# A change to a kernel

A Trainium2 kernel in Tile for eight cores. Each change is traced through the code before it is run; then its result is given, and at the end why.

## The inputs

From the reference program:

~~~python
kernel_name = 'mk_decoder_preln_d1_seqx_r8_2789e7'
~~~

The reference program's inputs, by name, type and shape, before any split over the cores:

~~~text
x: bfloat16 [32, 56, 128]
ctx_1024: bfloat16 [32, 1500, 128]
L0_attn_Wq: bfloat16 [128, 128]
L0_attn_Wk: bfloat16 [128, 128]
L0_attn_Wv: bfloat16 [128, 128]
L0_attn_Wo: bfloat16 [128, 128]
L0_xattn_wq: bfloat16 [128, 128]
L0_xattn_bq: bfloat16 [128]
L0_xattn_wk: bfloat16 [128, 128]
L0_xattn_bk: bfloat16 [128]
L0_xattn_wv: bfloat16 [128, 128]
L0_xattn_bv: bfloat16 [128]
L0_xattn_wo: bfloat16 [128, 128]
L0_xattn_bo: bfloat16 [128]
L0_ffn_w_router: bfloat16 [8, 128]
L0_ffn_w_gate: bfloat16 [256, 128]
L0_ffn_w_down: bfloat16 [8, 128, 256]
~~~

## The kernel

This version passes the check below. Parts that the changes do not touch are left out, as marked.

~~~python
import numpy as np
import ml_dtypes
import concourse.bass as bass
from concourse import mybir
F32 = mybir.dt.float32
BF16 = mybir.dt.bfloat16
F16 = mybir.dt.float16
ALU = mybir.AluOpType
AF = mybir.ActivationFunctionType
AX = mybir.AxisListType
ENG = mybir.EngineType
D = 128
H = 16
T = 56
S = 1500
NB = 4
KT = 12
GAMMA = 256.0
EPS = 1e-5
CAP = 280.0
# ... lines 21 to 27 stand in the diff
def _xpos(length):
    base = (np.arange(0, 8, 2, dtype=np.float32) + np.float32(3.2)) / np.float32(11.2)
    min_pos = -length // 2
    max_pos = length + min_pos
    power = np.arange(min_pos, max_pos, dtype=np.float32) / np.float32(128)
    scale = base[None, :].astype(np.float64) ** power[:, None].astype(np.float64)
    inv_freq = 1.0 / 10000.0 ** (np.arange(4, dtype=np.float64) / 4)
    ang = np.arange(length, dtype=np.float64)[:, None] * inv_freq[None, :]
    return np.sin(ang), np.cos(ang), scale
def _tables():
    p = np.arange(128)
    pair = (p % 8) // 2
    sin, cos, scale = _xpos(S)
    kc = (cos / scale).T[pair] / GAMMA
    ks = (sin / scale).T[pair] / GAMMA
    ktab = np.stack([kc, ks], axis=1).astype(np.float32)
    sin, cos, scale = _xpos(T)
    f = GAMMA * 8.0 ** -0.5
# ... lines 46 to 53 stand in the diff
        rot[2 * i, 2 * i + 1] = -1.0
        rot[2 * i + 1, 2 * i] = 1.0
# ... lines 56 to 62 stand in the diff
    odd = (p // 8) % 2
    hsel = np.stack([odd == 0, odd == 1], axis=1).astype(np.float32)
    sh = np.full((128, 1), -SHIFT)
    ffc = np.concatenate([eye, m32, valid, m4s, hsel, sh], axis=1).astype(np.float32)
    rank = np.zeros((8, 8), np.float32)
    for r in range(8):
        rank[r, :r] = 1.0
    return ktab, qtab, bfc, ffc, rank
def kernel(tc, ins, outs):
    nc = tc.nc
    x, ctx, out = ins["x"], ins["ctx_1024"], outs[0]
    ktab_d, qtab_d, bfc_d, ffc_d, rank_d = [
        nc.inline_tensor(a, name="const_%d" % i) for i, a in enumerate(_tables())
    ]
    with (
        tc.sbuf_pool(name="const", bufs=1) as cp,
        tc.sbuf_pool(name="work", bufs=2) as wp,
        tc.psum_pool(name="psum", bufs=1) as pp,
    ):
        def small():
            return pp.tile([128, 512], F32, name="mm", tag="mm", bufs=1)
        def obank():
            return pp.tile([128, 512], F32, name="ob", tag="ob", bufs=1)
        nc.scalar.preload_act_table_set("natural_log_exp_and_others")
        xt = cp.tile([128, 2, D], BF16, name="xt")
        epsc = cp.tile([128, 1], F32, name="epsc")
        xf = x.rearrange("b t d -> (b t) d")
        nc.vector.memset(epsc[:], EPS)
# ... lines 91 to 103 stand in the diff
        wrn = cp.tile([8, D], BF16, name="wrn")
        wgn = cp.tile([128, 2, D], BF16, name="wgn")
        wdn = cp.tile([128, 8, 256], BF16, name="wdn")
        rankw = cp.tile([128, 8], F32, name="rankw")
        def ctx_load(i):
            nc.sync.dma_start_transpose(out=ctxT[:, cuts[i]:cuts[i + 1]], in_=cflat[cuts[i]:cuts[i + 1], :])
        with tc.manual_schedule(engines={ENG.SP, ENG.Pool}):
            nc.sync.dma_start(out=xt[0:64, 0, :], in_=xf[0:64, :])
            nc.scalar.dma_start(out=xt[64:128, 0, :], in_=xf[56:120, :])
            nc.scalar.dma_start(out=bfc[:, 0:256], in_=bfc_d[:, 0:256])
            nc.sync.dma_start(out=bfc[:, 256:], in_=bfc_d[:, 256:])
            for i in (0, 1, 2, 5):
                nc.gpsimd.dma_start(out=wn[:, i, :], in_=ins[names[i]][:, :])
            nc.gpsimd.dma_start(out=bcol[:, 1:2], in_=ins["L0_xattn_bk"].rearrange("(p o) -> p o", o=1))
            nc.scalar.dma_start(out=ffc[:], in_=ffc_d[:, :])
# ... lines 119 to 137 stand in the diff
            pid = nc.sync.partition_id()
            nc.sync.dma_start(out=rankw[:], in_=rank_d[bass.ds(pid, 1), :].broadcast_to((128, 8)))
        e32 = ffc[:, 0:128]
        m32 = ffc[:, 128:130]
        valid = ffc[:, 130:131]
        m4s = ffc[:, 131:135]
        hsel = ffc[:, 135:137]
        shift = ffc[:, 137:138]
        ebf = bfc[:, 0:128]
        erot = bfc[:, 0:256]
        rotT = bfc[:, 128:256]
# ... lines 149 to 163 stand in the diff
        HW = W4 // 2
        PT = [[cp.tile([128, HW + 16], BF16, name="pt%d_%d" % (i, h)) for h in range(2)] for i in range(NPT)]
# ... lines 166 to 172 stand in the diff
        rx = cp.tile([112, NB, 8], F32, name="rx")
        for t in vself:
            nc.vector.memset(t[:, :, 16:17], 1.0)
        for t in PS:
            for h in range(2):
                nc.vector.memset(t[h][:, HW // 2:], 0.0)
        for t in PT:
            for h in range(2):
                nc.vector.memset(t[h][:, HW:], 0.0)
        for t in AT:
            nc.vector.memset(t[:], 0.0)
        for t in mx:
            nc.vector.memset(t[:], 0.0)
        for t in vaug:
            nc.vector.memset(t[:, :, :, 16:17], 1.0)
        def ln_stats(src, nm):
            st = wp.tile([128, 6], F32, name="st" + nm)
            mv = wp.tile([128, 2], F32, name="mv" + nm)
            rs = wp.tile([128, 1], F32, name="rs" + nm)
            nc.vector.bn_stats(st[:], src)
            nc.vector.bn_aggr(mv[:], st[:])
            nc.scalar.activation(rs[:], mv[:, 1:2], AF.Ln, bias=epsc[:])
            nc.scalar.activation(rs[:], rs[:], AF.Exp, scale=-0.5)
            return mv, rs
        def ln_apply(src, dst, mr):
            nc.vector.tensor_scalar(dst, src, mr[0][:, 0:1], mr[1][:], ALU.subtract, ALU.mult)
        def layernorm(src, dst, nm):
            ln_apply(src, dst, ln_stats(src, nm))
        def fin_norm(ob, n, rec, nm, A=None):
            op = ob[:, 0:136 * n].rearrange("p (n a c) -> p n a c", n=n, a=8)
            nc.vector.reciprocal(rec, op[0:112, :, :, 16])
            if A is None:
                A = wp.tile([112, n, 128], F16, name="A" + nm)[:]
            nc.vector.tensor_tensor(
                A.rearrange("p n (a c) -> p n a c", a=8),
                op[0:112, :, :, 0:16],
                rec.unsqueeze(3).broadcast_to((112, n, 8, 16)),
                ALU.mult,
            )
            return A
        def self_norm(op2, i):
            op = op2[:, :, 0:136].rearrange("p n (a c) -> p n a c", a=8)
            rec = rself[:, 2 * i:2 * i + 2, :]
            nc.vector.reciprocal(rec, op[0:112, :, :, 16])
            A = wp.tile([112, 2, 128], F16, name="As")
            nc.vector.tensor_tensor(
                A[:].rearrange("p n (a c) -> p n a c", a=8),
                op[0:112, :, :, 0:16],
                rec.unsqueeze(3).broadcast_to((112, 2, 8, 16)),
                ALU.mult,
            )
            return A
        def fin_tr(ob, A, n, at):
            tp = ob[:, 272:272 + 112 * n]
            for i in range(n):
                nc.tensor.matmul(tp[:, 112 * i:112 * (i + 1)], lhsT=A[:, i, :], rhs=ebf[0:112, 0:112], start=True, stop=True)
            nc.vector.tensor_copy(at[:, 0:n, 0:112], tp.rearrange("p (n c) -> p n c", n=n))
        def fin_wo(ob, n, at, w, b0):
            for i in range(n):
                po = 64 * ((b0 + i) % 2)
# ... lines 233 to 257 stand in the diff
            made.add((b, "m"))
            tp = small()
            nc.tensor.matmul(tp[:, 0:112], lhsT=mx[b % 2][:].rearrange("p a b -> p (a b)"), rhs=ebf[0:112, 0:112], start=True, stop=True)
            nc.vector.tensor_tensor(
                M2[b % 2][:],
                tp[:, 0:112].unsqueeze(1).broadcast_to((128, 2, 112)),
                m32[:].unsqueeze(2).broadcast_to((128, 2, 112)),
# ... lines 265 to 278 stand in the diff
            nc.vector.tensor_reduce(mx[b % 2][:, g, 0:2], ps[0:112, 0:2 * TAIL].rearrange("p (j s) -> p j s", j=2), AX.X, ALU.max, negate=True)
        xn = cp.tile([128, 2, D], F16, name="xn")
        xnT = [cp.tile([128, 128], F16, name="xnT%d" % i) for i in range(2)]
        skT = [cp.tile([128, 128], F16, name="skT%d" % i) for i in range(2)]
        sq = [cp.tile([128, 2, 4, T], F16, name="sq%d" % i) for i in range(2)]
        xnq = cp.tile([128, 2, D], F16, name="xnq")
        xqT = [cp.tile([128, 128], F16, name="xqT%d" % i) for i in range(2)]
        def self_t(i, ps):
            nc.tensor.matmul(ps[:, 0:128], lhsT=xn[:, i, :], rhs=ebf, start=True, stop=True)
            nc.vector.tensor_copy(xnT[i][:], ps[:, 0:128])
        def self_qkv(i, ps):
            nc.tensor.matmul(ps[:, 0:128], lhsT=wT[:, 0, :], rhs=xnT[i][:], start=True, stop=True)
            nc.tensor.matmul(ps[:, 128:256], lhsT=wT[:, 1, :], rhs=xnT[i][:], start=True, stop=True)
            nc.tensor.matmul(ps[:, 256:384], lhsT=xnT[i][:], rhs=wT[:, 2, :], start=True, stop=True)
            nc.vector.tensor_tensor(
                sq[i][:],
                ps[:, 0:128].rearrange("p (b t) -> p b t", b=2)[:, :, 0:T].unsqueeze(2).broadcast_to((128, 2, 4, T)),
                m4s.unsqueeze(1).unsqueeze(3).broadcast_to((128, 2, 4, T)),
                ALU.mult,
            )
            nc.scalar.copy(skT[i][:], ps[:, 128:256])
            nc.scalar.copy(vself[i][:, :, 0:16], ps[:, 256:384].rearrange("p (a c) -> p a c", a=8))
        def self_mask(pss):
            for g in range(4):
                nc.tensor.matmul(pss[g // 2][:, g % 2, 0:224], lhsT=ebf, rhs=cneg, start=True, stop=False, skip_group_check=True)
        def self_scores(i, pss):
            for bb in range(2):
                for g in range(4):
                    nc.tensor.matmul(
                        pss[g // 2][64 * bb:64 * bb + 64, g % 2, 0:224],
                        lhsT=skT[i][32 * g:32 * g + 32, 64 * bb:64 * bb + 64],
                        rhs=sq[i][32 * g:32 * g + 32, bb, :, :].rearrange("p a b -> p (a b)"),
                        start=False, stop=True, skip_group_check=True,
                    )
            for hf in range(2):
                nc.scalar.activation(
                    PS[i][hf][:, 0:448].rearrange("p (g c) -> p g c", g=2),
                    pss[hf][:, :, 0:224],
                    AF.Exp, bias=shift,
                )
        def self_pv(i, bb, op):
            r = slice(64 * bb, 64 * bb + 64)
            for hp in range(8):
                c0 = (hp % 4) * 112
                nc.tensor.matmul(op[:, hp * 17:hp * 17 + 17], lhsT=PS[i][hp // 4][r, c0:c0 + 128], rhs=vself[i][r, hp, :], start=True, stop=True)
        def self_res(i, ob):
            nc.vector.tensor_tensor(xres[:, i, :], xt[:, i, :], ob[:, 0:128], ALU.add)
        def cross_t(i, ps):
            nc.tensor.matmul(ps[:, 0:128], lhsT=xnq[:, i, :], rhs=ebf, start=True, stop=True)
            nc.vector.tensor_copy(xqT[i][:], ps[:, 0:128])
# ... lines 329 to 430 stand in the diff
        def moe_weights(k):
            ps = small()
            if k == 0:
                nc.tensor.matmul(ps[:, 256:264], lhsT=wrn[:], rhs=ebf[0:8, 0:8], start=True, stop=True)
                for c in range(2):
                    nc.tensor.matmul(ps[:, c * 128:(c + 1) * 128], lhsT=wgn[:, c, :], rhs=ebf, start=True, stop=True)
                nc.vector.tensor_copy(wrT[:], ps[:, 256:264])
                nc.vector.tensor_copy(wgT[:].rearrange("p a b -> p (a b)"), ps[:, 0:256])
            else:
                c, eh = (k - 1) // 2, (k - 1) % 2
                for e in range(4):
                    nc.tensor.matmul(ps[:, e * 128:(e + 1) * 128], lhsT=wdn[:, eh * 4 + e, c * 128:(c + 1) * 128], rhs=ebf, start=True, stop=True)
                nc.vector.tensor_copy(wdT[:, c, eh * 4:eh * 4 + 4, :].rearrange("p a b -> p (a b)"), ps[:])
        mask = cp.tile([128, 2, 8], BF16, name="mask")
        oh = cp.tile([128, 2, 2, 8], F32, name="oh")
        og = cp.tile([128, 2, 2, 8], F32, name="og")
        g12 = cp.tile([128, 2, 2], F32, name="g12")
        sume = cp.tile([128, 2], F32, name="sume")
        U = cp.tile([128, 2, 2, D], F32, name="U")
        lim = cp.tile([128, 2, 8], F32, name="lim")
        xn2 = cp.tile([128, 2, D], F32, name="xn2")
        x32 = cp.tile([128, 2, 128], F32, name="x32")
        x16 = cp.tile([128, 2, 128], F16, name="x16")
        lg = cp.tile([128, 2, 8], F32, name="lg")
        m8 = cp.tile([128, 2, 8], F32, name="m8")
        hid = cp.tile([128, 2, 256], BF16, name="hid")
        def moe_in(i):
            layernorm(xres[:, i, :], xn2[:, i, :], "c")
        def moe_t(i):
            ps = small()
# ... lines 461 to 463 left out
        def moe_route(i, alloc):
            ps = alloc()
# ... lines 466 to 468 left out
            nc.vector.tensor_scalar(mask[:, i, :], lg[:, i, :], m8[:, i, 1:2], valid, ALU.is_ge, ALU.mult)
        def moe_hid(i, alloc):
            ps = alloc()
            for c in range(2):
                nc.tensor.matmul(ps[:, c * 128:(c + 1) * 128], lhsT=wgT[:, c, :], rhs=x16[:, i, :], start=True, stop=True)
            th = wp.tile([128, 256], F32, name="th")
            nc.scalar.activation(th[:], ps[:, 0:256], AF.Exp, scale=-1.0)
            nc.scalar.activation(th[:], th[:], AF.Ln, bias=1.0)
            nc.scalar.activation(th[:], th[:], AF.Exp, scale=-1.0)
            nc.vector.tensor_tensor(hid[:, i, :], th[:], ps[:, 0:256], ALU.mult)
        def moe_gate(i):
            for j in range(2):
                nc.gpsimd.tensor_scalar(oh[:, i, j, :], lg[:, i, :], m8[:, i, j:j + 1], None, ALU.is_equal)
            nm = wp.tile([128, 1], F32, name="nm")
            nc.gpsimd.tensor_scalar(nm[:], m8[:, i, 0:1], -1.0, None, ALU.mult)
            ex = wp.tile([128, 8], F32, name="ex")
            nc.scalar.activation(ex[:], lg[:, i, :], AF.Exp, bias=nm[:], accum_out=sume[:, i:i + 1])
            nc.scalar.activation(g12[:, i, :], m8[:, i, 0:2], AF.Exp, bias=nm[:])
            nc.gpsimd.tensor_tensor(og[:, i, :, :], oh[:, i, :, :], g12[:, i, :].unsqueeze(2).broadcast_to((128, 2, 8)), ALU.mult)
        def down_mm(i, n, ps):
            for c in range(2):
                nc.tensor.matmul(ps, lhsT=hid[:, i, c * 128:(c + 1) * 128], rhs=wdT[:, c, n * 4:n * 4 + 4, :].rearrange("p a b -> p (a b)"), start=(c == 0), stop=(c == 1))
        def select(i, n, ps):
            for e in range(4 * n, 4 * n + 4):
                y = ps[:, (e % 4) * 128:(e % 4 + 1) * 128]
                for j in range(2):
                    if e == 0:
                        nc.vector.tensor_scalar_mul(U[:, i, j, :], y, oh[:, i, j, 0:1])
                    else:
                        nc.vector.scalar_tensor_tensor(U[:, i, j, :], y, oh[:, i, j, e:e + 1], U[:, i, j, :], ALU.mult, ALU.add)
        def moe_down(i, n):
            ps = small()
            down_mm(i, n, ps[:])
            select(i, n, ps[:])
        with tc.psum_pool(name="main", bufs=1, reuse_waits="tile") as mp:
            def big():
                return mp.tile([128, 2, 512], F32, name="sc", tag="sc", bufs=3)
# ... lines 506 to 520 stand in the diff
                        sl[hf][:, :, 0:448].rearrange("p g (j c) -> p g j c", j=2),
                        AF.Exp,
                    )
            obs = {}
            def pvmm(n):
                b, jp = n // 6, n % 6
                if jp == 0:
                    obs[b] = obank()
                op = obs[b]
                for jj in range(2):
                    kt = 2 * jp + jj
                    for hp in range(8):
                        c0 = jj * 448 + (hp % 4) * 112
                        nc.tensor.matmul(op[:, hp * 17:hp * 17 + 17], lhsT=PT[n % NPT][hp // 4][:, c0:c0 + 128], rhs=vaug[b][:, kt, hp, :], start=(kt == 0 and hp == 0), stop=(kt == KT - 1), skip_group_check=True)
            def fin_b(b, A):
                fin_tr(obs[b], A, 1, AT[b % 2])
            def fin_c(b):
# ... lines 538 to 556 stand in the diff
            def late1():
                ps = small()
                self_pv(1, 1, ps)
                A = wp.tile([112, 2, 128], F16, name="As")
                fin_norm(ob1[0], 1, rself[:, 2:3, :], "s", A[:, 0:1, :])
                fin_norm(ps, 1, rself[:, 3:4, :], "s", A[:, 1:2, :])
                ob1.append(A)
            def late2():
                fin_tr(ob1[0], ob1[1], 2, AT[1])
            def late3():
                fin_wo(ob1[0], 2, AT[1], 0, 0)
                self_res(1, ob1[0])
            def late4():
                layernorm(xres[:, 1, :], xnq[:, 1, :], "b")
                nc.gpsimd.tensor_tensor(xres[:, 1, :], xres[:, 1, :], cbias[:], ALU.add)
            def late5():
                cross_t(1, small())
# ... lines 574 to 588 stand in the diff
                if queue:
# ... lines 590 to 596 stand in the diff
                    if n + 1 < 24:
# ... lines 598 to 604 stand in the diff
                        pop()
                        late3()
                        late4()
                        pop()
                    elif jp == 0:
                        fin_b(b - 1, A)
                        pop()
                        fin_c(b - 1)
                        pop()
                    else:
                        pop()
                        if n == 2:
                            pvmm(0)
                        if jp == 1 or n == 2:
# ... lines 619 to 626 stand in the diff
                    pop()
                fin_b(3, A)
                fin_c(3)
            moe_in(1)
            moe_t(1)
            moe_route(1, small)
            pc_ = obank()
            nc.tensor.matmul(pc_[:, 16:24], lhsT=ones, rhs=mask[:, 0, :], start=True, stop=False)
            nc.tensor.matmul(pc_[:, 16:24], lhsT=ones, rhs=mask[:, 1, :], start=False, stop=True)
            tot = cp.tile([128, 8], F32, name="tot")
            nc.vector.tensor_copy(tot[:], pc_[:, 16:24])
            every = cp.tile([128, 8, 8], F32, name="every")
            groups = [list(range(8))]
            with tc.collective(replica_groups=groups, shared_outs=[every[:]], sems=1) as cc:
                inc = cc.remote_dma_broadcast_einops(every[:], tot[:], remote_sem=cc.sems[0], repeat="R p f -> S p R f")
                cc.wait_inc(cc.sems[0], inc, acquire=[every[:]])
            moe_hid(1, lambda: big()[:, 0, :])
            moe_gate(1)
            pc2 = small()
            nc.tensor.matmul(pc2[:, 0:8], lhsT=tri, rhs=mask[:, 0, :], start=True, stop=True)
            nc.tensor.matmul(pc2[:, 8:16], lhsT=ones, rhs=mask[:, 0, :], start=True, stop=False)
            nc.tensor.matmul(pc2[:, 8:16], lhsT=tri, rhs=mask[:, 1, :], start=False, stop=True)
            nc.vector.tensor_scalar(lim[:].rearrange("p a b -> p (a b)"), pc2[:, 0:16], -1.0, CAP, ALU.mult, ALU.add)
            yp = big()
# ... lines 651 to 655 left out
            nc.gpsimd.tensor_scalar(se[:], sume[:], 1e-6, None, ALU.mult)
            ew = wp.tile([128, 8, 8], F32, name="ew")
            nc.vector.tensor_tensor(ew[:], every[:], rankw[:].unsqueeze(2).broadcast_to((128, 8, 8)), ALU.mult)
            off = wp.tile([128, 8], F32, name="off")
            nc.vector.tensor_reduce(off[:], ew[:].rearrange("p r e -> p e r"), AX.X, ALU.add)
            keep = wp.tile([128, 2, 8], F32, name="keep")
            nc.vector.tensor_tensor(keep[:], lim[:], off[:].unsqueeze(1).broadcast_to((128, 2, 8)), ALU.is_ge)
            kk = wp.tile([128, 2, 2, 8], F32, name="kk")
            nc.vector.tensor_tensor(kk[:], og[:], keep[:].unsqueeze(2).broadcast_to((128, 2, 2, 8)), ALU.mult)
            kd = wp.tile([128, 2, 2], F32, name="kd")
            nc.vector.tensor_reduce(kd[:], kk[:], AX.X, ALU.add)
            sg = wp.tile([128, 2], F32, name="sg")
            nc.vector.tensor_tensor(sg[:], kd[:, :, 0], kd[:, :, 1], ALU.add)
            nc.vector.tensor_tensor(sg[:], sg[:], se[:], ALU.add)
            nc.vector.reciprocal(sg[:], sg[:])
            nc.vector.tensor_tensor(kd[:], kd[:], sg[:].unsqueeze(2).broadcast_to((128, 2, 2)), ALU.mult)
            ob = cp.tile([128, 2, D], BF16, name="ob_out")
            for i in range(2):
                nc.vector.scalar_tensor_tensor(xres[:, i, :], U[:, i, 0, :], kd[:, i, 0:1], xres[:, i, :], ALU.mult, ALU.add)
            for i in range(2):
                nc.vector.scalar_tensor_tensor(ob[:, i, :], U[:, i, 1, :], kd[:, i, 1:2], xres[:, i, :], ALU.mult, ALU.add)
            oall = cp.tile([128, 8, 2 * D], BF16, name="oall")
            obf = ob[:].rearrange("p a b -> p (a b)")
            with tc.collective(replica_groups=groups, shared_outs=[oall[:]], sems=1) as cc:
                inc = cc.remote_dma_broadcast_einops(oall[:], obf, remote_sem=cc.sems[0], repeat="R p f -> S p R f")
                cc.wait_inc(cc.sems[0], inc, acquire=[oall[:]])
            dst = out.rearrange("(r i b) t d -> b t (r i) d", r=8, i=2, b=2)
            for b2, eng in ((0, nc.sync), (1, nc.scalar)):
                eng.dma_start(out=dst[b2], in_=oall[64 * b2:64 * b2 + T, :, :].rearrange("p r (i d) -> p (r i) d", i=2))
~~~

## The check

Each version is built for the chip and then run in the instruction-level simulator with its race detector on. The run must end, and the outputs must be finite and agree with the reference within bounds. A version can fail by a data race, a semaphore race, a deadlock, NaN or inf, wrong values, a read of memory that it has not written, or a refusal by the build. The simulator fills memory that was never written with NaN and refuses most reads of bytes that still belong to an earlier tile. Tile gives a tile its slot at its first write; tiles of one tag take their slots in the order in which the code first writes them, while other ready work may be reordered; a deadlock over slots is found when the kernel is built.

## Change 1, to the kernel above

~~~diff
--- before.py
+++ after.py
@@ -21,7 +21,7 @@
 TAIL = 160
 SHIFT = 7.0
 W4 = 2 * H * T
-CH = [(i * 256, min(256, S - i * 256)) for i in range(6)]
+CH = [(i * 512, min(512, S - i * 512)) for i in range(3)]
 def input_shard_spec():
     ax = ("core_a", "core_b", "hbm")
     return {"x": (ax, None, None), "ctx_1024": (ax, None, None)}
@@ -46,8 +46,7 @@
     qc = (cos * scale).T[pair] * f
     qs = (sin * scale).T[pair] * f
     m4 = ((p[:, None] // 8) % 4 == np.arange(4)[None, :]).astype(np.float64)
-    qtab = np.stack([m4[:, :, None] * qc[:, None, :], m4[:, :, None] * qs[:, None, :]], axis=1)
-    qtab = qtab.astype(np.float32)
+    qtab = np.stack([np.stack([qc, qs], axis=1), np.stack([qs, -qc], axis=1)], axis=1).astype(np.float32)
     eye = np.eye(128)
     rot = np.zeros((128, 128))
     for i in range(64):
@@ -56,7 +55,7 @@
     tri = (p[:, None] <= p[None, :]).astype(np.float64)
     cneg = np.where((p % 64)[:, None] <= np.arange(T)[None, :], 0.0, -30000.0)
     cneg = np.tile(cneg, (1, 4))
-    bfc = np.concatenate([eye, rot.T, tri, np.ones((128, 128)), cneg], axis=1).astype(ml_dtypes.bfloat16)
+    bfc = np.concatenate([eye, rot.T, tri, np.ones((128, 128)), cneg, m4], axis=1).astype(ml_dtypes.bfloat16)
     m32 = np.stack([p % 32 == 0, p % 32 == 1], axis=1).astype(np.float32)
     valid = ((p % 64) < 56).astype(np.float32)[:, None]
     m4s = m4 / np.sqrt(8.0)
@@ -91,13 +90,13 @@
         nc.vector.memset(xt[96:128, 1, :], 0.0)
         wn = cp.tile([128, 8, D], BF16, name="wn")
         names = ["L0_attn_Wq", "L0_attn_Wk", "L0_attn_Wv", "L0_attn_Wo", "L0_xattn_wq", "L0_xattn_wk", "L0_xattn_wv", "L0_xattn_wo"]
-        bfc = cp.tile([128, 512 + 4 * T], BF16, name="bfc")
+        bfc = cp.tile([128, 516 + 4 * T], BF16, name="bfc")
         ffc = cp.tile([128, 138], F32, name="ffc")
         ctxT = cp.tile([128, NB * S], BF16, name="ctxT")
         cflat = ctx.rearrange("b s d -> (b s) d")
         cuts = [0, 1504, 3008, 4512, 6000]
         ktab = cp.tile([128, 2, S], F32, name="ktab")
-        qtab = cp.tile([128, 2, 4, T], F32, name="qtab")
+        qtab = cp.tile([128, 2, 2, T], F32, name="qtab")
         bcol = cp.tile([128, 4], BF16, name="bcol")
         nc.vector.memset(bcol[:, 3:4], 0.0)
         brow = cp.tile([1, D], BF16, name="brow")
@@ -119,19 +118,18 @@
             nc.scalar.dma_start(out=xt[0:64, 1, :], in_=xf[112:176, :])
             ctx_load(0)
             nc.sync.dma_start(out=xt[64:120, 1, :], in_=xf[168:224, :])
-            nc.sync.dma_start(out=ktab[:, :, 1280:S], in_=ktab_d[:, :, 1280:S])
+            nc.sync.dma_start(out=ktab[:, :, 1024:S], in_=ktab_d[:, :, 1024:S])
             for i in (6, 3, 7, 4):
                 nc.gpsimd.dma_start(out=wn[:, i, :], in_=ins[names[i]][:, :])
             nc.gpsimd.dma_start(out=bcol[:, 0:1], in_=ins["L0_xattn_bq"].rearrange("(p o) -> p o", o=1))
             nc.gpsimd.dma_start(out=bcol[:, 2:3], in_=ins["L0_xattn_bv"].rearrange("(p o) -> p o", o=1))
             nc.gpsimd.dma_start(out=brow[:], in_=ins["L0_xattn_bo"].rearrange("(o p) -> o p", o=1))
-            nc.sync.dma_start(out=ktab[:, :, 0:256], in_=ktab_d[:, :, 0:256])
+            nc.sync.dma_start(out=ktab[:, :, 0:512], in_=ktab_d[:, :, 0:512])
             nc.sync.dma_start(out=qtab[:], in_=qtab_d[:, :, :, :])
             ctx_load(1)
-            nc.sync.dma_start(out=ktab[:, :, 256:768], in_=ktab_d[:, :, 256:768])
+            nc.sync.dma_start(out=ktab[:, :, 512:1024], in_=ktab_d[:, :, 512:1024])
             ctx_load(2)
             ctx_load(3)
-            nc.sync.dma_start(out=ktab[:, :, 768:1280], in_=ktab_d[:, :, 768:1280])
             nc.sync.dma_start(out=wrn[:], in_=ins["L0_ffn_w_router"][:, :])
             nc.sync.dma_start(out=wgn[:], in_=ins["L0_ffn_w_gate"].rearrange("(c p) d -> p c d", p=128))
             nc.sync.dma_start(out=wdn[:], in_=ins["L0_ffn_w_down"].rearrange("e p h -> p e h"))
@@ -149,15 +147,18 @@
         tri = bfc[:, 256:384]
         ones = bfc[:, 384:512]
         cneg = bfc[:, 512:736]
+        m4b = bfc[:, 736:740]
         wT = cp.tile([128, 3, D], BF16, name="wT")
         wos = [[cp.tile([128, D], BF16, name="wos%d%d" % (w, h)) for h in range(2)] for w in range(2)]
-        xw = cp.tile([128, 5, D], BF16, name="xw")
+        xw = cp.tile([128, 2, D], BF16, name="xw")
+        wkT = cp.tile([128, D], BF16, name="wkT")
+        wvT = cp.tile([128, D], BF16, name="wvT")
         woT = cp.tile([128, D], BF16, name="woT")
         biasq = cp.tile([128, 2], F32, name="biasq")
         biask = cp.tile([128, 2], F32, name="biask")
         bvb = cp.tile([128, D], BF16, name="bvb")
         cbias = cp.tile([128, D], F32, name="cbias")
-        kT = cp.tile([128, NB, S], F16, name="kT")
+        kT = [[cp.tile([128, S], F16, name="kT%d_%d" % (b, j)) for j in range(2)] for b in range(NB)]
         vaug = [cp.tile([128, KT, 8, 17], F16, name="vaug%d" % b) for b in range(NB)]
         vself = [cp.tile([128, 8, 17], F16, name="vself%d" % i) for i in range(2)]
         NPT = 5
@@ -166,7 +167,7 @@
         PS = [[cp.tile([128, HW // 2 + 16], F16, name="ps%d_%d" % (i, h)) for h in range(2)] for i in range(2)]
         mx = [cp.tile([112, 4, 32], BF16, name="mx%d" % i) for i in range(2)]
         M2 = [cp.tile([128, 2, 112], BF16, name="m2_%d" % i) for i in range(2)]
-        qbd = [cp.tile([128, 4, T], F16, name="qbd%d" % b) for b in range(NB)]
+        qbd = [cp.tile([128, 2, 4, T], F16, name="qbd%d" % b) for b in range(NB)]
         AT = [cp.tile([128, 2, 128], F16, name="at%d" % i) for i in range(2)]
         xres = cp.tile([128, 2, D], F32, name="xres")
         rself = cp.tile([112, NB, 8], F32, name="rself")
@@ -233,25 +234,30 @@
                 for h2 in range(2):
                     nc.tensor.matmul(ob[po:po + 64, 0:128], lhsT=at[:, i, 56 * h2:56 * h2 + 64], rhs=wos[w][h2][:], start=(h2 == 0), stop=(h2 == 1))
         made = set()
-        def kproj_chunk(b, c):
+        def kproj_chunk(b, c, alloc=None, act=False, pool=True):
             made.add((b, c))
             c0, n = CH[c]
-            ps = small()
-            nc.tensor.matmul(ps[:, 0:n], lhsT=xw[:, 2, :], rhs=ctxT[:, b * S + c0:b * S + c0 + n], start=True, stop=True)
-            nc.tensor.matmul(ps[:, 256:256 + n], lhsT=xw[:, 3, :], rhs=ctxT[:, b * S + c0:b * S + c0 + n], start=True, stop=True)
-            t1 = wp.tile([128, 256], F32, name="kt1", bufs=4)
-            t2 = wp.tile([128, 256], F32, name="kt2", bufs=4)
-            nc.vector.scalar_tensor_tensor(t1[:, 0:n], ps[:, 0:n], biask[:, 0:1], ktab[:, 0, c0:c0 + n], ALU.add, ALU.mult)
-            nc.vector.scalar_tensor_tensor(t2[:, 0:n], ps[:, 256:256 + n], biask[:, 1:2], ktab[:, 1, c0:c0 + n], ALU.add, ALU.mult)
-            nc.gpsimd.tensor_tensor(kT[:, b, c0:c0 + n], t1[:, 0:n], t2[:, 0:n], ALU.add)
+            ps = (alloc or small)()
+            nc.tensor.matmul(ps[:, 0:n], lhsT=wkT[:], rhs=ctxT[:, b * S + c0:b * S + c0 + n], start=True, stop=True)
+            if not pool:
+                for j in range(2):
+                    nc.vector.scalar_tensor_tensor(kT[b][j][:, c0:c0 + n], ps[:, 0:n], biask[:, 0:1], ktab[:, j, c0:c0 + n], ALU.add, ALU.mult)
+                return
+            kt = wp.tile([128, 512], F32, name="kt", bufs=6)
+            if act:
+                nc.scalar.activation(kt[:, 0:n], ps[:, 0:n], AF.Identity, bias=biask[:, 0:1])
+            else:
+                nc.vector.tensor_scalar_add(kt[:, 0:n], ps[:, 0:n], biask[:, 0:1])
+            for j in range(2):
+                nc.gpsimd.tensor_tensor(kT[b][j][:, c0:c0 + n], kt[:, 0:n], ktab[:, j, c0:c0 + n], ALU.mult)
         def key0(kt):
             return kt * 128 if kt < KT - 1 else S - 128
-        def vproj_chunk(b, q, alloc):
+        def vproj_chunk(b, q, alloc, eng=None):
             ps = alloc()
             for j in range(4):
                 k0 = b * S + key0(q * 4 + j)
-                nc.tensor.matmul(ps[:, j * 128:(j + 1) * 128], lhsT=ctxT[:, k0:k0 + 128], rhs=xw[:, 4, :], start=True, stop=True)
-            nc.scalar.copy(vaug[b][:, q * 4:q * 4 + 4, :, 0:16], ps[:].rearrange("p (j a c) -> p j a c", j=4, a=8))
+                nc.tensor.matmul(ps[:, j * 128:(j + 1) * 128], lhsT=ctxT[:, k0:k0 + 128], rhs=wvT[:], start=True, stop=True)
+            (eng or nc.scalar.copy)(vaug[b][:, q * 4:q * 4 + 4, :, 0:16], ps[:].rearrange("p (j a c) -> p j a c", j=4, a=8))
             if q == 2:
                 nc.gpsimd.memset(vaug[b][0:36, KT - 1, :, :], 0.0)
         def m2_build(b):
@@ -265,14 +271,14 @@
                 ALU.mult,
             )
         def standin_mm(b, g, ps):
-            q = qbd[b][:].rearrange("p a t -> p (a t)")
             for j in range(2):
-                nc.tensor.matmul(
-                    ps[0:112, j * TAIL:(j + 1) * TAIL],
-                    lhsT=q[32 * g:32 * g + 32, j * 112:(j + 1) * 112],
-                    rhs=kT[32 * g:32 * g + 32, b, S - TAIL:S],
-                    start=True, stop=True,
-                )
+                for r in range(2):
+                    nc.tensor.matmul(
+                        ps[0:112, j * TAIL:(j + 1) * TAIL],
+                        lhsT=qbd[b][32 * g:32 * g + 32, r, 2 * j:2 * j + 2, :].rearrange("p a t -> p (a t)"),
+                        rhs=kT[b][r][32 * g:32 * g + 32, S - TAIL:S],
+                        start=(r == 0), stop=(r == 1),
+                    )
         def standin_piece(b, g):
             ps = small()
             standin_mm(b, g, ps[:])
@@ -329,102 +335,108 @@
         def cross_mm(i, ps):
             nc.tensor.matmul(ps[:, 0:128], lhsT=xw[:, 0, :], rhs=xqT[i][:], start=True, stop=True)
             nc.tensor.matmul(ps[:, 128:256], lhsT=xw[:, 1, :], rhs=xqT[i][:], start=True, stop=True)
-        def cross_rot(b, ps, eng):
+        def cross_rot(b, ps):
             bb = b % 2
-            t1 = wp.tile([128, 4, T], F32, name="qt1")
-            t2 = wp.tile([128, 4, T], F32, name="qt2")
-            for j, t in enumerate((t1, t2)):
-                src = ps[:, j * 128 + bb * 64:j * 128 + bb * 64 + T].unsqueeze(1).broadcast_to((128, 4, T))
+            ts = [wp.tile([128, 2, T], F32, name="qt%d" % j) for j in range(2)]
+            for j, t in enumerate(ts):
+                src = ps[:, j * 128 + bb * 64:j * 128 + bb * 64 + T].unsqueeze(1).broadcast_to((128, 2, T))
                 nc.vector.scalar_tensor_tensor(t[:], src, biasq[:, j:j + 1], qtab[:, j, :, :], ALU.add, ALU.mult)
-            eng.tensor_tensor(qbd[b][:], t1[:], t2[:], ALU.add)
+            qq = wp.tile([128, 2, T], F16, name="qq")
+            nc.vector.tensor_tensor(qq[:], ts[0][:], ts[1][:], ALU.add)
+            nc.vector.tensor_tensor(
+                qbd[b][:],
+                qq[:].unsqueeze(2).broadcast_to((128, 2, 4, T)),
+                m4b.unsqueeze(1).unsqueeze(3).broadcast_to((128, 2, 4, T)),
+                ALU.mult,
+            )
         ALLE = {ENG.PE, ENG.Activation, ENG.DVE, ENG.Pool}
         with tc.psum_pool(name="pro", bufs=1) as pro, tc.manual_schedule(engines=ALLE):
             def c2():
                 return pro.tile([128, 2, 512], F32, name="c2", tag="c2", bufs=2)
+            def ch():
+                return pro.tile([128, 512], F32, name="ch", tag="ch", bufs=1)
             def fl():
-                return pro.tile([128, 512], F32, name="fl", tag="fl", bufs=2)
+                return pro.tile([128, 512], F32, name="fl", tag="fl", bufs=1)
             mr0 = ln_stats(xt[:, 0, :], "a")
             ln_apply(xt[:, 0, :], xn[:, 0, :], mr0)
-            psw = fl()
+            psw = ch()
             for i in range(3):
                 nc.tensor.matmul(psw[:, i * 128:(i + 1) * 128], lhsT=wn[:, i, :], rhs=ebf, start=True, stop=True)
             nc.scalar.copy(wT[:].rearrange("p a b -> p (a b)"), psw[:, 0:384])
             sc0 = [c2(), c2()]
             self_mask(sc0)
             self_t(0, fl())
-            self_qkv(0, fl())
-            psk = fl()
-            nc.tensor.matmul(psk[:, 0:256], lhsT=wn[:, 5, :], rhs=erot, start=True, stop=True)
-            nc.scalar.copy(xw[:, 2:4, :].rearrange("p a b -> p (a b)"), psk[:, 0:256])
+            self_qkv(0, ch())
+            psk = small()
+            nc.tensor.matmul(psk[:, 0:128], lhsT=wn[:, 5, :], rhs=ebf, start=True, stop=True)
+            nc.tensor.matmul(psk[:, 128:129], lhsT=ebf, rhs=bcol[:, 1:2], start=True, stop=True)
+            nc.scalar.copy(wkT[:], psk[:, 0:128])
+            nc.scalar.copy(biask[:, 0:1], psk[:, 128:129])
             self_scores(0, sc0)
             mr1 = ln_stats(xt[:, 1, :], "a")
-            ln_apply(xt[:, 1, :], xn[:, 1, :], mr1)
-            psb = fl()
-            nc.tensor.matmul(psb[:, 0:1], lhsT=ebf, rhs=bcol[:, 1:2], start=True, stop=True)
-            nc.tensor.matmul(psb[:, 1:2], lhsT=rotT, rhs=bcol[:, 1:2], start=True, stop=True)
-            nc.vector.tensor_copy(biask[:], psb[:, 0:2])
-            kproj_chunk(0, 5)
-            psv = fl()
-            for k, i in enumerate((6, 3, 7)):
+            kproj_chunk(0, 2, fl, act=True)
+            psv = small()
+            for k, i in enumerate((3, 6, 7)):
                 nc.tensor.matmul(psv[:, k * 128:(k + 1) * 128], lhsT=wn[:, i, :], rhs=ebf, start=True, stop=True)
-            nc.scalar.copy(xw[:, 4, :], psv[:, 0:128])
-            for w in range(2):
-                for h2 in range(2):
-                    nc.scalar.activation(wos[w][h2][:], psv[:, 128 + w * 128:256 + w * 128], AF.Copy, scale=hsel[:, h2:h2 + 1])
-                if w == 0:
-                    op0 = c2()
-                    self_pv(0, 0, op0[:, 0, :])
-                    self_pv(0, 1, op0[:, 1, :])
+            for h2 in range(2):
+                nc.scalar.activation(wos[0][h2][:], psv[:, 0:128], AF.Copy, scale=hsel[:, h2:h2 + 1])
+            nc.scalar.copy(wvT[:], psv[:, 128:256])
+            op0 = c2()
+            self_pv(0, 0, op0[:, 0, :])
+            self_pv(0, 1, op0[:, 1, :])
             A0 = self_norm(op0, 0)
-            nc.scalar.copy(woT[:], psv[:, 256:384])
-            self_t(1, fl())
+            kproj_chunk(0, 0, fl, act=True)
             ob = obank()
             fin_tr(ob, A0, 2, AT[0])
-            vproj_chunk(0, 0, fl)
+            ln_apply(xt[:, 1, :], xn[:, 1, :], mr1)
+            vproj_chunk(0, 0, ch)
             fin_wo(ob, 2, AT[0], 0, 0)
             self_res(0, ob)
-            mrb0 = ln_stats(xres[:, 0, :], "b")
-            self_qkv(1, fl())
             psq = fl()
             nc.tensor.matmul(psq[:, 0:256], lhsT=wn[:, 4, :], rhs=erot, start=True, stop=True)
-            nc.scalar.copy(xw[:, 0:2, :].rearrange("p a b -> p (a b)"), psq[:, 0:256])
+            nc.tensor.matmul(psq[:, 256:257], lhsT=ebf, rhs=bcol[:, 0:1], start=True, stop=True)
+            nc.tensor.matmul(psq[:, 257:258], lhsT=rotT, rhs=bcol[:, 0:1], start=True, stop=True)
+            mrb0 = ln_stats(xres[:, 0, :], "b")
+            nc.scalar.copy(xw[:].rearrange("p a b -> p (a b)"), psq[:, 0:256])
+            nc.scalar.copy(biasq[:], psq[:, 256:258])
             ln_apply(xres[:, 0, :], xnq[:, 0, :], mrb0)
-            ps = fl()
-            nc.tensor.matmul(ps[:, 0:1], lhsT=ebf, rhs=bcol[:, 0:1], start=True, stop=True)
-            nc.tensor.matmul(ps[:, 1:2], lhsT=rotT, rhs=bcol[:, 0:1], start=True, stop=True)
-            nc.scalar.copy(biasq[:], ps[:, 0:2])
             vproj_chunk(0, 1, fl)
-            cross_t(0, fl())
-            sc1 = [c2(), c2()]
-            self_mask(sc1)
-            psx = fl()
+            cross_t(0, ch())
+            self_t(1, ob)
+            psx = ch()
             cross_mm(0, psx)
-            kproj_chunk(0, 0)
-            cross_rot(0, psx, nc.vector)
-            self_scores(1, sc1)
+            cross_rot(0, psx)
             vproj_chunk(0, 2, fl)
             pss = [c2(), c2()]
             for g in range(4):
                 standin_mm(0, g, pss[g // 2][:, g % 2, :])
-            cross_rot(1, psx, nc.gpsimd)
             for hf in range(2):
                 nc.vector.tensor_reduce(
                     mx[0][:, 2 * hf:2 * hf + 2, 0:2],
                     pss[hf][0:112, :, 0:2 * TAIL].rearrange("p g (j s) -> p g j s", j=2),
                     AX.X, ALU.max, negate=True,
                 )
+            kproj_chunk(0, 1, fl, act=True)
+            vproj_chunk(1, 0, fl)
+            cross_rot(1, psx)
+            m2_build(0)
+            sc1 = [c2(), c2()]
+            self_mask(sc1)
+            self_qkv(1, ch())
+            self_scores(1, sc1)
+            for h2 in range(2):
+                nc.scalar.activation(wos[1][h2][:], psv[:, 256:384], AF.Copy, scale=hsel[:, h2:h2 + 1])
+            nc.scalar.copy(woT[:], psv[:, 256:384])
             nc.gpsimd.tensor_copy(bvb[:], bcol[:, 2:3].broadcast_to((128, 128)))
-            for q in range(3):
-                vproj_chunk(1, q, fl)
             ps = fl()
             nc.tensor.matmul(ps[:, 0:128], lhsT=bvb[:], rhs=woT[:], start=True, stop=False)
             nc.tensor.matmul(ps[:, 0:128], lhsT=ones[0:1, :], rhs=brow[:], start=False, stop=True)
             nc.scalar.copy(cbias[:], ps[:, 0:128])
             nc.gpsimd.tensor_tensor(xres[:, 0, :], xres[:, 0, :], cbias[:], ALU.add)
-            m2_build(0)
-            for b in range(2, NB):
-                for q in range(3):
-                    vproj_chunk(b, q, fl)
+            for c in (2, 0, 1):
+                kproj_chunk(1, c, ch, act=True)
+            for q in (1, 2):
+                vproj_chunk(1, q, fl)
         wrT = cp.tile([128, 8], F32, name="wrT")
         wgT = cp.tile([128, 2, 128], BF16, name="wgT")
         wdT = cp.tile([128, 2, 8, 128], BF16, name="wdT")
@@ -506,15 +518,20 @@
             def scores(n):
                 b, jp = n // 6, n % 6
                 sl = [big(), big()]
-                q = qbd[b][:].rearrange("p a t -> p (a t)")
+                q = qbd[b][:].rearrange("p r a t -> p r (a t)")
                 m2 = M2[b % 2][:].rearrange("p a t -> p (a t)")
                 for jj in range(2):
                     k0 = key0(2 * jp + jj)
-                    assert {(b, k0 // 256), (b, (k0 + 127) // 256), (b, "m")} <= made, (n, queue)
-                    for g in range(4):
-                        nc.tensor.matmul(sl[g // 2][:, g % 2, jj * 224:(jj + 1) * 224], lhsT=ones[32 * g:32 * g + 32, :], rhs=m2[32 * g:32 * g + 32, :], start=True, stop=False)
-                    for g in range(4):
-                        nc.tensor.matmul(sl[g // 2][:, g % 2, jj * 224:(jj + 1) * 224], lhsT=kT[32 * g:32 * g + 32, b, k0:k0 + 128], rhs=q[32 * g:32 * g + 32, :], start=False, stop=True)
+                    assert {(b, k0 // 512), (b, (k0 + 127) // 512), (b, "m")} <= made, n
+                    for r in range(3):
+                        for g in range(4):
+                            rows = slice(32 * g, 32 * g + 32)
+                            nc.tensor.matmul(
+                                sl[g // 2][:, g % 2, jj * 224:(jj + 1) * 224],
+                                lhsT=ones[rows, :] if r == 0 else kT[b][r - 1][rows, k0:k0 + 128],
+                                rhs=m2[rows, :] if r == 0 else q[rows, r - 1, :],
+                                start=(r == 0), stop=(r == 2),
+                            )
                 for hf in range(2):
                     nc.scalar.activation(
                         PT[n % NPT][hf][:, 0:HW].rearrange("p (j g c) -> p g j c", j=2, g=2),
@@ -538,19 +555,6 @@
                 fin_wo(obs[b], 1, AT[b % 2], 1, b)
                 po = 64 * (b % 2)
                 nc.vector.tensor_tensor(xres[po:po + 64, b // 2, :], xres[po:po + 64, b // 2, :], obs[b][po:po + 64, 0:128], ALU.add)
-            def prep(b):
-                P = []
-                K = lambda c: P.append(lambda: kproj_chunk(b, c))
-                K(5)
-                K(0)
-                for g in range(4):
-                    P.append(lambda g=g: standin_piece(b, g))
-                    if g == 1:
-                        K(1)
-                P.append(lambda: m2_build(b))
-                for c in range(2, 5):
-                    K(c)
-                return P
             def late0():
                 ob1[0] = obank()
                 self_pv(1, 0, ob1[0][:])
@@ -574,15 +578,18 @@
             def late6():
                 ps = small()
                 cross_mm(1, ps)
-                cross_rot(2, ps, nc.gpsimd)
-                cross_rot(3, ps, nc.gpsimd)
+                cross_rot(2, ps)
+                cross_rot(3, ps)
             ob1 = [None]
             K = lambda b, c: [lambda: kproj_chunk(b, c)]
             SI = lambda b, g: [lambda: standin_piece(b, g)]
             F = lambda f, *a: [lambda: f(*a)]
-            def prep(b):
-                return K(b, 5) + K(b, 0) + SI(b, 0) + SI(b, 1) + K(b, 1) + SI(b, 2) + SI(b, 3) + F(m2_build, b) + K(b, 2) + K(b, 3) + K(b, 4)
-            queue = K(0, 2) + K(0, 3) + K(0, 4) + prep(1)[:8] + F(late5) + F(late6) + prep(1)[8:] + prep(2) + prep(3)
+            V = lambda b, q: [lambda: vproj_chunk(b, q, small, nc.vector.tensor_copy)]
+            def stand(b):
+                return SI(b, 0) + SI(b, 1) + SI(b, 2) + SI(b, 3) + F(m2_build, b)
+            queue = stand(1) + F(late5) + F(late6)
+            queue += K(2, 2) + K(2, 0) + K(2, 1) + V(2, 0) + V(2, 1) + V(2, 2) + stand(2)
+            queue += K(3, 2) + K(3, 0) + K(3, 1) + V(3, 0) + V(3, 1) + V(3, 2) + stand(3)
             queue += [lambda k=k: moe_weights(k) for k in range(5)]
             queue += F(moe_in, 0) + F(moe_t, 0) + F(moe_route, 0, small) + F(moe_hid, 0, small) + F(moe_gate, 0) + F(moe_down, 0, 0) + F(moe_down, 0, 1)
             def pop():
@@ -590,7 +597,6 @@
                     queue.pop(0)()
             with tc.manual_schedule(engines=ALLE):
                 scores(0)
-                kproj_chunk(0, 1)
                 A = None
                 for n in range(24):
                     b, jp = n // 6, n % 6
@@ -598,7 +604,6 @@
                         scores(n + 1)
                     if n == 0:
                         late0()
-                        pop()
                         late1()
                     elif n == 1:
                         late2()
@@ -619,8 +624,6 @@
                             pvmm(n - 1)
                         pvmm(n)
                         pop()
-                        if jp in (2, 4):
-                            pop()
                     if jp == 5:
                         A = fin_norm(obs[b], 1, rx[:, b:b + 1, :], "x")
                 while queue:
~~~

### Trace

1. The hunks, in the diff's order.
 - `CH` becomes three chunks of at most 512 keys: (0,512), (512,512), (1024,476).
 - The host `qtab` becomes [128, 2, 2, 56]. `bfc` gains four columns, `m4`.
 - The tiles `bfc` and `qtab` are resized, and the `ktab` loads are recut.
 - `xw` shrinks to two planes; `wkT` and `wvT` are new. `kT` becomes eight tiles, and `qbd` gains an axis of 2.
 - `kproj_chunk` uses one matmul, tag `kt` with bufs=6, and optionally ACT. `vproj_chunk` reads `wvT`.
 - `standin_mm` accumulates two matmuls.
 - `cross_rot` builds `qq`, then `qbd`. Pool `pro` now has c2 (2 bufs of 2 banks), ch (1) and fl (1), and its body is reordered; `psk` and `psv` move to tag `mm`.
 - `scores` uses three matmuls per group. `prep` goes; the queue is rebuilt with `V` and `stand`; two pops and one kproj call go.

2. PSUM banks. `mm` 1 + `ob` 1 + c2 4 + ch 1 + fl 1 = 8. In the main phase, sc is 3 × 2 = 6, plus 2, again 8. Both fill PSUM exactly and fit.

3. Tables. Is `bfc` as wide as its array? 128 + 128 + 128 + 128 + 224 + 4 = 740 = 516 + 4·56. The slice `bfc[:, 736:740]` is the m4 part, and the load `bfc[:, 256:]` covers it.
 The `ktab` loads cover 1024:1500, 0:512 and 512:1024, hence every column. The 476-wide chunk ends at 1500, so no byte of `ktab` is read unwritten.

4. Is the rotation algebra still right? The old score was q'·(k·kc + Rk·ks), with q' = q·qc + Rq·qs. Moving R across gives (Rᵀq')·(k·ks). With Rᵀ = −R, R² = −1 and pair-equal tables, Rᵀq' = q·qs − Rq·qc.
 The new table row r=1 is [qs, −qc] over j, because `np.stack([np.stack([qc, qs], axis=1), np.stack([qs, -qc], axis=1)], axis=1)` has axis 1 = j and axis 2 = r: j=0 gives (qc, qs), j=1 gives (qs, −qc). So r=0 is q·qc + Rq·qs and r=1 is q·qs − Rq·qc. It matches.
 The mask m4 that the old table held is now applied by `m4b`.

5. Operands. `kproj_chunk` writes n ≤ 512 fp32, one bank. Its Pool multiply reads `kt` and `ktab`, both SBUF, so GpSimd never touches PSUM. The PSUM reads are by ACT or DVE. `scores` accumulates with `start=(r == 0)`; each (g, jj) region takes its first write at r=0. All four r=0 starts precede the r=1 matmuls. Groups g=0 and g=1 lie in different banks of a `[128, 2, 512]` tile. At jj=1 the start comes after jj=0 has finished in that bank, so clearing bits harms nothing pending.
 `standin_mm` closes j=0 before j=1 starts. Legal.

6. SBUF growth: `kT` +12000 bytes, `kt` +4096, `qbd` +1792, less some for `qtab`, `qt` and `xw`. The large printed tiles (`ctxT` 12000, `ktab` 12000, `kT` 24000, `vaug` about 13 KB, `PT` about 18 KB) are far below what the Trainium skill gives per partition, about 208 KiB.

7. Queue against the assertion `{(b, k0 // 512), (b, (k0 + 127) // 512), (b, "m")} <= made`. For b=0, chunks 2, 0, 1 and `m2_build(0)` are all called in the prologue. For b=1 the chunks are made there, and (1, "m") is the fifth queue item. For b=2 it is item 18, needed at `scores(12)` in trip n=11; ordinary trips show two pops each, so trips 1 to 10 give about 20. Part of that loop is left out. For b=3, item 29 is needed at trip 17, against about 32 pops. No early stop is visible.

8. Slots of c2, ch and fl in the prologue. c2: `sc0` takes both; `op0` follows `sc0`'s exp; `pss` takes two after `self_norm`; `sc1` takes two after the reduces. Each earlier tile's last reader is printed before the next first write.
 ch: `psw`, `self_qkv(0)`, `vproj_chunk(0, 0)`, `cross_t(0)`, then `psx`, whose last reader is `cross_rot(1, psx)`, printed before `self_qkv(1, ch())`. fl: `psq` is read by two `nc.scalar.copy` lines before `vproj_chunk(0, 1, fl)`. These three tags close.

9. Tag `mm`, bufs=1. `psk = small()` is written and then read by the `wkT` and `biask` copies, after which `psv = small()` follows. The first readers of `psv` are `wos[0]` and `wvT`. Its last readers are far below:
 `nc.scalar.activation(wos[1][h2][:], psv[:, 256:384], AF.Copy, ...)` and `nc.scalar.copy(woT[:], psv[:, 256:384])`.
 Is another `small()` tile first written between? `m2_build(0)` stands before `sc1 = [c2(), c2()]`, and its body has `tp = small()` and then `nc.tensor.matmul(tp[:, 0:112], lhsT=mx[b % 2]...)`. So yes: `tp` needs the only `mm` slot while `psv` still has three reads to come.

10. Can ACT do those reads first? The block runs under `tc.manual_schedule(engines=ALLE)`, with PE and Activation both in the set, so each follows the code's order.
 On ACT, the `wos[1]` copies stand behind the copies of `self_qkv(1, ch())` (`skT[1]`, `vself[1]`) and the two Exp activations of `self_scores(1, sc1)`. Those read PSUM that PE writes in `self_qkv(1)`, `self_mask(sc1)` and `self_scores(1)`.
 On PE, these matmuls stand after the `tp` matmul of `m2_build(0)`. The cycle:
 - PE's `tp` matmul needs the release of `psv`.
 - That release needs ACT's `wos[1]` and `woT` copies.
 - Those need ACT to pass the Exp of `self_scores(1)`.
 - That Exp needs PE matmuls queued behind the `tp` matmul.
 Nothing breaks it: `bufs=1` gives no second slot, and a tile is released only after all its accessors.

11. Does the old order show the same wait? There `psv = fl()` had two slots, `woT` was copied before the next `fl()`, and `mm` was free at `m2_build(0)`. Both the move of `psv` to `small()` and the later `wos[1]` copies are new here.

12. Weighing. Arithmetic, tables, banks and legality held up wherever lines are printed. The single certain fault is the slot cycle on tag `mm`, which no engine timing can avoid while manual order holds, and it would be met when the schedule is built, before any value is computed. The forecast is a deadlock. The remaining doubt is whether manual ordering binds ACT strictly, since free reordering could run the three copies early.

Verdict before the run: it deadlocks (chance of passing: 6 in 100).

### Result

The version deadlocked.

~~~text
concourse.bass_interp.DeadlockException: Deadlock detected!
Tile mm_437 (needed by I-438, InstMatmult from kernel.py::266) is waiting for a slot of tag 'mm' (without tag= or offset=, a tile's tag is its name) of pool 'psum' (bufs=1); all of that tag's slots are held by mm_307.
If the tiles on a line above must be live at the same time, raise bufs= for their tag or give some of them another tag.
Core 0, ins I-439, InstTensorTensor from kernel.py::267 deadlocked waiting for instruction I-438, InstMatmult from kernel.py::266 to complete in instruction I-439
Core 0, ins I-442, InstMatmult from kernel.py::309 deadlocked waiting for instruction I-438, InstMatmult from kernel.py::266 to start in instruction I-442
Core 0, ins I-443, InstMatmult from kernel.py::309 deadlocked waiting for instruction I-442, InstMatmult from kernel.py::309 to start in instruction I-443
Core 0, ins I-444, InstMatmult from kernel.py::309 deadlocked waiting for instruction I-443, InstMatmult from kernel.py::309 to start in instruction I-444
Core 0, ins I-447, InstMatmult from kernel.py::296 deadlocked waiting for instruction I-445, InstMatmult from kernel.py::309 to start in instruction I-447
Core 0, ins I-448, InstMatmult from kernel.py::297 deadlocked waiting for instruction I-447, InstMatmult from kernel.py::296 to start in instruction I-448
Core 0, ins I-449, InstMatmult from kernel.py::298 deadlocked waiting for instruction I-448, InstMatmult from kernels/ti
~~~

## Trying a fix

Steps 9 and 10 found this. mm_437 is `tp` of `m2_build(0)`, whose matmul is I-438. mm_307 is `psv`. I-442 and I-447 are the matmuls of `self_mask(sc1)` and `self_qkv(1, ch())` queued behind it. `m2_build(0)` must follow the last reads of `psv`.

~~~diff
--- before.py
+++ after.py
@@ -420,5 +420,4 @@
             vproj_chunk(1, 0, fl)
             cross_rot(1, psx)
-            m2_build(0)
             sc1 = [c2(), c2()]
             self_mask(sc1)
@@ -428,4 +427,5 @@
                 nc.scalar.activation(wos[1][h2][:], psv[:, 256:384], AF.Copy, scale=hsel[:, h2:h2 + 1])
             nc.scalar.copy(woT[:], psv[:, 256:384])
+            m2_build(0)
             nc.gpsimd.tensor_copy(bvb[:], bcol[:, 2:3].broadcast_to((128, 128)))
             ps = fl()
~~~

PE now issues the `self_scores(1, sc1)` matmuls before `tp`, so ACT can reach the `wos[1]` and `woT` copies and release `psv`. Nothing between the old and new places reads `M2[0]`, and `scores(0)` still follows. No tile or byte is added. The remaining risk is a fault hidden behind the deadlock, such as a numerical one in the new key path or a main-phase wait in a left-out line; none shows in the printed code. Chance of passing: 84 in 100.

The patched version passed the check.

The run confirms that first writing `tp` after the last `psv` reads removes the deadlock and that no further fault fails the check; the patched version was not run on a chip. The patch cures the fault and keeps every part of the change. It gives up having `m2_build(0)` ahead of the second self-attention block. The three reads could instead be placed right after the `wvT` copy, untested here.

## Why change 1 failed

The rule follows from `bufs=1` on tag `mm` and from `manual_schedule(engines=ALLE)`: a reader that must release the slot may not stand, in its engine's order, behind an instruction that needs work queued behind the next first write on that tag, on the engine that makes that write. Before the change `psv` was an `fl` tile, so its reads could not hold the slot that `m2_build(0)` takes.

On a chip. The build stops while the instructions are being ordered, so no program exists and nothing reaches a chip.

The trace in hindsight. The forecast was right, and steps 9 and 10 decided it. One sentence of step 7 is false: "Part of that loop is left out". The lines missing from the kernel's print stand in the diff. They show no pop in trip 0 and two in each later trip while the queue lasts, so trips 1 to 10 give 20 and trips 1 to 16 give 32. Items 18 and 29 agree with the code, so that step's conclusion stands.

The result settles step 12's doubt, whether Activation might run the copies early: it did not. The patched version passes with the rotation algebra, tables, banks and queue unchanged, which in the simulator settles the doubts about those too.

To carry over. When a tile moves to a tag with one slot inside a manually ordered block, list its last readers and the next first write on that tag, hidden ones inside helpers such as `m2_build` included. Then check that no reader stands, in its engine's order, behind that write or behind an instruction that needs the write or work queued behind it on its engine.
